# A change to a kernel

A Trainium2 kernel in raw Bass. Each change is traced through the code before it is run; then its result is given, and at the end why.

## The inputs

From the reference program:

~~~python
kernel_name = 'mk_hybrid_d1_jaxref_r8_e87bd2'
~~~

The reference program's inputs, by name, type and shape:

~~~text
L0_attn_a_hidden_state: float32 [1, 1024, 512]
L0_attn_a_wq: float32 [512, 512]
L0_attn_a_bq: float32 [512]
L0_attn_a_wk: float32 [512, 128]
L0_attn_a_bk: float32 [128]
L0_attn_a_wv: float32 [512, 128]
L0_attn_a_bv: float32 [128]
L0_attn_a_wo: float32 [512, 512]
L0_attn_a_bo: float32 [512]
L0_attn_b_scales_q: float32 [4, 4096]
L0_attn_b_scales_k: float32 [4, 1024]
L0_attn_b_scales_v: float32 [4, 1024]
L0_attn_b_scales_o: float32 [32, 512]
L0_attn_b_qw_q: int32 [512, 4096]
L0_attn_b_qw_k: int32 [512, 1024]
L0_attn_b_qw_v: int32 [512, 1024]
L0_attn_b_qw_o: int32 [4096, 512]
L0_ffn_W_base: float32 [512, 512]
L0_ffn_b_base: float32 [512]
L0_ffn_W_router: float32 [8, 512]
L0_ffn_A: float32 [8, 16, 512]
L0_ffn_B: float32 [8, 512, 16]
~~~

## The kernel

This version passes the check below. Parts that the changes do not touch are left out, as marked.

~~~python
from contextlib import ExitStack
import numpy as np
import concourse.bass as bass
from concourse import mybir
P = 128
S = 1024
D = 512
T = S // P
KC = D // P
HALF = S // 2
NH = 32
G = 8
R = NH // G
HD = D // NH
K_PART = (0, 0, 1, 0, 1, 2)
Q_PART = (0, 1, 0, 2, 1, 0)
STACK = HD * len(K_PART)
NEG = 3
KT = S // P
MM = R * (HALF // P) * 2
PTS = 4
VW = 32
TURN_AT = 4
ROWS_AT = (13, 18)
RING = 3
ITEMS = MM + 3
def max_at(k):
    return k + (k >= 4) + (k >= 12) + (k >= 16)
MAX_OF = {max_at(k): k for k in range(MM)}
BW = R * P + 2 * P
BH = R + 1
SC_B = float(P) ** -0.5
ZERO = 8.0
NE = 8
RANK = 16
ER = NE * RANK
SCALING = 2.0
EPS = 1e-5
PSCALE = 2.0 ** 15
XSCALE = 2.0 ** 10
WSCALE = 2.0 ** 12
HEADROOM = 2.0 ** 3
STAGES = 4
CHUNKS = KC + R
FW = KC * D + KC * NE + KC * ER + 2 * D
HALF_D = P // 2
# ... lines 47 to 52 left out
ALU = mybir.AluOpType
ACT = mybir.ActivationFunctionType
AX = mybir.AxisListType
ds = bass.ds
def build(nc, x_d, wq_d, bq_d, wk_d, bk_d, wv_d, bv_d, wo_d, bo_d,
# ... lines 58 to 62 left out
    with ExitStack() as ctx:
        def sb(name, shape, dt=F32):
            return ctx.enter_context(nc.sbuf_tensor(name, shape, dt))
        def sem(name):
            return ctx.enter_context(nc.semaphore(name))
# ... lines 68 to 82 left out
        def ffn_weights(block):
            parts, at = [], 0
            for n in (KC * D, KC * (NE + ER), D, D):
                parts.append(block[:, at:at + n])
                at += n
            wbT_, raT_ = (w.rearrange("p (k n) -> p k n", k=KC) for w in parts[0:2])
            return wbT_, raT_, parts[2], parts[3]
        wbT, raT, bT, bb = ffn_weights(fw[:])
        wrT, aT = raT[:, :, 0:NE], raT[:, :, NE:]
        def scoped(mem, name, shape, dt=F32):
            return mem.enter_context(nc.sbuf_tensor(name, shape, dt))
# ... lines 94 to 119 left out
        with ExitStack() as mem:
            xTh, xTl = (scoped(mem, f"xT{c}", [P, KC, S], F16) for c in "hl")
            qTh, qTl = (scoped(mem, f"qT{c}", [P, 2, R, P], F16) for c in "hl")
            kTh, kTl = (scoped(mem, f"kT{c}", [P, S + P], F16) for c in "hl")
            vh, vl = (scoped(mem, f"v{c}", [P, T + 2, P], F16) for c in "hl")
            cTh, cTl = (scoped(mem, f"cT{c}", [P, R, P], F16) for c in "hl")
# ... lines 126 to 148 left out
        def norm_views(at):
            return (at[:, 0:6 * T].rearrange("p (t n) -> p t n", n=6),
                    at[:, 6 * T:8 * T].rearrange("p (t n) -> p t n", n=2),
                    at[:, 8 * T:14 * T].rearrange("p (n t) -> p n t", t=T))
        def pairs(at):
            return at.rearrange("p (b j n) -> p b j n", b=2, j=2)
        norm_a = norm_views(tmp[:, 2 * D:2 * D + 14 * T])
        norm_b = norm_views(ftmp[:, 4 * D:4 * D + 14 * T])
        norms = (norm_a, norm_b, norm_b, norm_b)
        xh_a = [tmp[:, b * D:b * D + D] for b in range(2)]
        xh_b = [ftmp[:, b * D:b * D + D] for b in range(4)]
        xhs = (xh_a, xh_b, xh_b, xh_b)
        at = 4 * D + 16 * T
        hid, hidT = pairs(ftmp[:, at:at + 4 * P]), pairs(ftmp[:, at + 4 * P:at + 8 * P])
        pick = ftmp[:, at + 8 * P:at + 8 * P + 4 * NE].rearrange("p (j a n) -> p j a n", j=2, a=2)
        def turn_bank(phase, t):
            if phase == 2 and t >= T // 2:
                return 4 + t % 2
            if phase == 3 and t < T // 2:
                return 6 + t % 2
            return t % 2
        BASE = (6, 7, 4, 5)
        def v_slot(t, par):
            return t if t > 1 else t + T * par
        def k_slot(t, par):
            return T - t if par else t
        ps = ctx.enter_context(nc.psum_tensor("ps", [P, 8, 512], F32))
        scratch = nc.dram_tensor("scratch", (5, 3, P, S), BF16, kind="Internal").ap()
        sp_n = nc.dram_tensor("sp_n", (KC, G, BW), F32, kind="Internal").ap()
        so_n = nc.dram_tensor("so_n", (NH, D), F32, kind="Internal").ap()
        top_d = nc.dram_tensor("top_d", (4, G), F32, kind="Internal").ap()
        by_group = "c (g n) -> g c n"
        SCALES = tuple(zip((0, 32, 64, 96), (KC * D, KC * P, KC * P, R * D),
                           (sq_d.rearrange(by_group, g=G), sk_d.rearrange(by_group, g=G), sv_d.rearrange(by_group, g=G),
                            so_d.rearrange("(g c) n -> g c n", g=G)),
                           (sp_n[:, :, 0:R * P].rearrange("c g n -> g c n"),
                            sp_n[:, :, R * P:R * P + P].rearrange("c g n -> g c n"),
                            sp_n[:, :, R * P + P:].rearrange("c g n -> g c n"),
                            so_n.rearrange("(g c) n -> g c n", g=G))))
        s_x = [sem(f"s_x{t}") for t in range(T)]
# ... lines 189 to 274 left out
        def flat(bank, n):
            return ps[:, bank:bank + 2, :].rearrange("p b n -> p (b n)")[:, 0:n]
        def before(g, t, k):
            return (g, t - k) if t >= k else (g - 1, t - k + T)
        def after(g, t):
            return (g, t + 1) if t < T - 1 else (g + 1, 0)
        def exists(g, t):
            return not (isinstance(g, int) and g < 0)
        def steps(step):
            for g in range(G):
                for t in range(T):
                    step(g, t, g % 2)
        block = ctx.enter_context(nc.Block())
        @block.sync
        def _(sp):
# ... lines 290 to 299 left out
            for n, j in enumerate((4, 0, 1, 2, 3)):
# ... lines 301 to 304 left out
                for b in range(len(K_PART)):
                    rows = slice(HD * b, HD * b + HD)
                    dst, part = (ks[rows], K_PART[b]) if j == 4 else (qs[rows, 8 * j:8 * j + 8, :], Q_PART[b])
                    sp.dma_start(dst, scratch[n, part].rearrange("(h d) n -> d h n", d=HD)).then_inc(s_stk[j], 16)
            sp.wait_ge(s_qk, 5)
            sp.wait_ge(s_v, 2)
# ... lines 311 to 324 left out
            for i, (r0, n, _, dst) in enumerate(SCALES):
                sp.wait_ge(s_snn, 2 * i + 2)
                sp.dma_start(dst, sn[r0:r0 + G, 0:n].rearrange("g (c n) -> g c n", c=KC)).then_inc(s_sns, 16)
                sp.dma_start(top_d[i:i + 1, :].rearrange("o g -> g o"), top[r0:r0 + G, 0:1],
                             allow_slow_non_contiguous=True).then_inc(s_sns, 16)
# ... lines 330 to 336 left out
            def load_chunk(g, c):
                if c < KC:
                    for c0, w, w_d in ((0, R * P, qq_d), (R * P, P, qk_d), (R * P + P, P, qv_d)):
                        sp.dma_start(st[:, c % STAGES, c0:c0 + w].bitcast(I32),
                                     w_d[c * P:(c + 1) * P, ds(g * w, w)]).then_inc(s_wl[c], 16)
                    sp.dma_start(scale[:, c % 2, :],
                                 sp_n[c:c + 1, ds(g, 1), :].rearrange("o g n -> (o g n)").partition_broadcast(P)).then_inc(s_wl[c], 16)
                else:
                    h = c - KC
                    sp.dma_start(st[:, c % STAGES, 0:D].bitcast(I32), qo_d[ds(g * (R * P) + h * P, P), :]).then_inc(s_wl[c], 16)
                    sp.dma_start(scale[:, c % 2, 0:D],
                                 so_n[ds(g * R + h, 1), :].rearrange("o n -> (o n)").partition_broadcast(P)).then_inc(s_wl[c], 16)
            load_chunk(0, 0)
            load_chunk(0, 1)
            def natural(b):
                sp.wait_ge(s_fx, 2 * b + 2)
                for n in (2 * b, 2 * b + 1):
                    for f in range(2):
                        sp.dma_start(xnat[f:P:2, n, :],
                                     x[HALF // 8 * (n % 2):HALF // 8 * (n % 2) + HALF // 8, 2 * b + f, :]
                                     ).then_inc(s_nat[b], 16)
# ... lines 358 to 405 left out
            def add_base_bias(buf, phase, bias):
                for t in range(T):
                    pool.wait_ge(s_xh, T * phase + t + 1)
                    pool.tensor_tensor(buf[:, t, :], buf[:, t, :], bias, ALU.add).then_inc(s_xb, 1)
            add_base_bias(x, 1, bb)
            def rope_add(v):
                pool.wait_ge(s_rope, v * 3 + 3)
                pool.tensor_tensor(rc1, rc1, rc2, ALU.add).then_inc(s_rpa, 1)
            def low_part(g, c, par):
                pool.wait_ge(s_wh, g * CHUNKS + c + 1)
                if c < KC:
                    pool.tensor_tensor(wl[:, par, c, :], st[:, c % STAGES, :], wh[:, par, c, :],
                                       ALU.subtract).then_inc(s_wlp, 1)
                else:
                    pool.tensor_tensor(wol[:, par, c - KC, :], st[:, c % STAGES, 0:D], woh[:, par, c - KC, :],
                                       ALU.subtract).then_inc(s_wlp, 1)
            def step(g, t, par):
                last = isinstance(g, int) and g == G - 1
                if not (last and t == T - 1):
                    rope_add(g * T + t + 1)
                if not last:
                    low_part(g + 1, t, 1 - par)
# ... lines 428 to 433 left out
        def _(act):
            def root(phase, half):
                nrm = norms[phase][2]
                c = slice(half * T // 2, (half + 1) * T // 2)
                act.wait_ge(s_st, 2 * phase + half + 1)
                nc.scalar.activation(nrm[:, 1, c], nrm[:, 0, c], ACT.Sqrt).then_inc(s_sq, 1)
            def tokens(phase, *tiles):
                for t in tiles:
                    c = slice(t * P, (t + 1) * P)
                    dst = (xT[:, :, c], xTw[:, :, c], xTh_il[:, :, t // 2, t % 2, :], xT[:, :, c])[phase]
                    act.wait_ge(s_lntr, T * phase + t + 1)
                    nc.scalar.activation(dst, ps[:, turn_bank(phase, t), :].rearrange("p (k n) -> p k n", k=KC),
                                         ACT.Copy, scale=XSCALE if phase == 2 else 1.0).then_inc(s_xt, 1)
            root(0, 0)
            tokens(0, 0, 1, 2, 3)
# ... lines 449 to 462 left out
            def row_copy(v, r, bank):
                g, f = v
                n = (g * 2 + f) * 2 + r
                act.wait_ge(s_rt, n + 1)
                nc.scalar.activation(
                    qs[STACK:STACK + NEG, ds(g * R + 2 * r, 2), f * HALF:(f + 1) * HALF],
                    ps[STACK:STACK + NEG, bank, :].bitcast(BF16).rearrange("p (h n) -> p h n", h=2),
                    ACT.Copy).then_inc(s_rw, 1)
            def o_copy(u):
                act.wait_ge(s_pv, u * KT + KT)
                nc.scalar.activation(osb[:], ps[:, 3, :], ACT.Copy).then_inc(s_ob, 1)
            def exps(g, last, first=False):
                for f in range(2):
                    u = g * 2 + f
                    for e in range(2 * KT):
# ... lines 478 to 483 left out
                        if e == 1 and not (first and f == 0):
                            o_copy(u - 1)
                        if e in (7, 9) and not (last and f == 1):
                            row_copy((g + f, 1 - f), (e - 7) // 2, ROWS_AT[(e - 7) // 2] % RING)
            for r in range(2):
# ... lines 489 to 493 left out
            o_copy(2 * G - 1)
            def high_part(g, c, par):
                act.wait_ge(s_dq, g * CHUNKS + c + 1)
                if c < KC:
                    nc.scalar.activation(wh[:, par, c, :], st[:, c % STAGES, :], ACT.Copy).then_inc(s_wh, 1)
                else:
                    nc.scalar.activation(woh[:, par, c - KC, :], st[:, c % STAGES, 0:D], ACT.Copy).then_inc(s_wh, 1)
            def gate(q, p):
                act.wait_ge(s_fd, q * (T // 2) + p + 1)
                nc.scalar.activation(rts[:, 1, :], rts[:, 0, :], ACT.Exp).then_inc(s_fe, 1)
            def hidden_turned(q, p):
                act.wait_ge(s_ft, q * (T // 2) + p + 1)
                nc.scalar.activation(hidT[:, p % 2].rearrange("p j n -> p (j n)"), ps[:, 2 + p % 2, 0:2 * P],
                                     ACT.Copy).then_inc(s_fc, 1)
            root(1, 0)
            tokens(1, 0, 1, 2, 3)
            root(1, 1)
            gate(0, 0)
            tokens(1, 4, 5, 6, 7)
            high_part(0, 0, 0)
            high_part(0, 1, 0)
            hidden_turned(0, 0)
            gate(0, 1)
            high_part(0, 2, 0)
            high_part(0, 3, 0)
            hidden_turned(0, 1)
            gate(0, 2)
            root(2, 0)
            hidden_turned(0, 2)
            gate(0, 3)
            tokens(2, 0, 1)
            high_part(0, 4, 0)
            high_part(0, 5, 0)
            tokens(2, 2, 3)
            hidden_turned(0, 3)
            high_part(0, 6, 0)
            high_part(0, 7, 0)
            root(2, 1)
            def values(v, par, t):
                act.wait_ge(s_rope, v * 3 + 3)
                nc.scalar.activation(vh[:, v_slot(t, par), :], ps[:, 7, P:2 * P], ACT.Copy,
                                     scale=HEADROOM / (XSCALE * WSCALE)).then_inc(s_vb, 1)
            def turned(v, t, par):
                act.wait_ge(s_qkT, v + 1)
                nc.scalar.activation(qTh[:, t % 2].rearrange("p h n -> p (h n)"), ps[:, 6, :], ACT.Copy,
                                     scale=HEADROOM / (XSCALE * WSCALE)).then_inc(s_qke, 1)
                c = k_slot(t, par) * P
                nc.scalar.activation(kTh[:, c:c + P], ps[:, 7, 0:P], ACT.Copy,
                                     scale=HEADROOM / (XSCALE * WSCALE)).then_inc(s_qke, 1)
            def context_high(g, t):
                u = g * T + t
                if exists(*before(g, t, 1)):
                    act.wait_ge(s_op, u)
                act.wait_ge(s_pvb, u + 1)
                nc.scalar.activation(cTh[:].rearrange("p h n -> p (h n)"), ps[:, 5, :], ACT.Copy,
                                     scale=1.0 / PSCALE).then_inc(s_ch_b, 1)
            def step(g, t, par):
                u = g * T + t
                n = (t + 1) * P
                last = isinstance(g, int) and g == G - 1
                end = last and t == T - 1
                g2, t2 = after(g, t)
                def exponentials(h):
                    if exists(*before(g, t, 1)) is False:
                        act.wait_ge(s_nat[h], 64)
                        act.wait_ge(s_xh, 2 * T + 2 * h + 2)
                    act.wait_ge(s_mxb, u * R + h + 1)
                    nc.scalar.activation(nmb[:, h:h + 1], nmr[:, h:h + 1], ACT.Copy,
                                         scale=factor[:, par, 0:1]).then_inc(s_nb, 1)
                    act.wait_ge(s_nb, u * R + h + 1)
                    nc.scalar.activation(pr[:, h, 0:n], flat(2 * (h % 2), n), ACT.Exp, bias=nmb[:, h:h + 1],
                                         scale=factor[:, par, 0:1], accum_out=den[:, h:h + 1]).then_inc(s_eb, 1)
                def sums(a):
                    act.wait_ge(s_eb, u * R + 2 * a + 2)
                    nc.scalar.activation(sums_scaled[:, 2 * a:2 * a + 2], den[:, 2 * a:2 * a + 2], ACT.Copy,
                                         scale=1.0 / PSCALE).then_inc(s_dn, 1)
                def high(h):
                    if h % 2 == 0:
                        act.wait_ge(s_rd, u * 2 + h // 2 + 1)
                    if exists(*before(g, t, 1)):
                        act.wait_ge(s_tp[h], u * 16)
                    nc.scalar.activation(hl[:, h, 0:n], pr[:, h, 0:n], ACT.Copy,
                                         scale=rden[:, h:h + 1]).then_inc(s_hi, 1)
                exponentials(0)
                exponentials(1)
                sums(0)
                if not end:
                    values(u + 1, par if t < T - 1 else 1 - par, t2)
                high(0)
                high(1)
                if not last:
                    high_part(g + 1, t, 1 - par)
                if not end:
                    turned(u + 1, t2, par if t < T - 1 else 1 - par)
                exponentials(2)
                exponentials(3)
                sums(1)
                if exists(*before(g, t, 1)):
                    context_high(*before(g, t, 1))
                high(2)
                high(3)
            values(0, 0, 0)
            tokens(2, 4, 5)
            turned(0, 0, 0)
            tokens(2, 6, 7)
            steps(step)
            root(3, 0)
            context_high(G - 1, T - 1)
            tokens(3, 0, 1, 2, 3)
            root(3, 1)
            gate(1, 0)
            tokens(3, 4, 5, 6, 7)
            hidden_turned(1, 0)
# ... lines 607 to 612 left out
        def _(dve):
            links = [0]
            def link(ins):
                ins.then_inc(s_dve, 1)
                links[0] += 1
                dve.wait_ge(s_dve, links[0])
            def statistics(phase, src, *tiles):
                for t in tiles:
                    nc.vector.bn_stats(norms[phase][0][:, t, :], src[:, t, :]).then_inc(s_bn, 1)
# ... lines 622 to 635 left out
            def normal(phase, src, *tiles):
                mv, nrm = norms[phase][1:3]
                slots = xhs[phase]
                for t in tiles:
                    i = T * phase + t
                    if t >= len(slots) or phase == 2:
                        dve.wait_ge(s_lntr, i - len(slots) + 1)
                    nc.vector.tensor_scalar(slots[t % len(slots)], src[:, t, :], mv[:, t, 0:1], nrm[:, 5, t:t + 1],
                                            ALU.subtract, ALU.mult).then_inc(s_xh, 1)
# ... lines 645 to 653 left out
            def q_parts(n):
                dve.wait_ge(s_q32, 2 * n + 2)
                if n >= 1:
                    dve.wait_ge(s_p2, n)
                    dve.wait_ge(s_p3, n)
                nc.vector.tensor_tensor(r32, q32, parts[:, n % 2, 0, :], ALU.subtract).then_inc(s_r1, 1)
                dve.wait_ge(s_r1, n + 1)
                dve.wait_ge(s_p2, n + 1)
                nc.vector.tensor_tensor(parts[:, n % 2, 2, :], r32, parts[:, n % 2, 1, :], ALU.subtract).then_inc(s_p3, 1)
# ... lines 663 to 674 left out
            def normalise_scales():
                dve.wait_ge(s_sn, 16 * 4)
                for i, (r0, n, _, _) in enumerate(SCALES):
                    rows = slice(r0, r0 + G)
                    nc.vector.tensor_reduce(top[rows, 0:1], sn[rows, 0:n], AX.X, ALU.max,
                                            apply_absolute_value=True).then_inc(s_snn, 1)
                    dve.wait_ge(s_snn, 2 * i + 1)
                    link(nc.vector.tensor_scalar(top[rows, 0:1], top[rows, 0:1], 1e-30, None, ALU.max))
                    link(nc.vector.reciprocal(top[rows, 1:2], top[rows, 0:1]))
                    nc.vector.tensor_scalar(sn[rows, 0:n], sn[rows, 0:n], top[rows, 1:2], WSCALE,
                                            ALU.mult, ALU.mult).then_inc(s_snn, 1)
            def weight(n):
                dve.wait_ge(s_wt, n + 1)
                src = ps[:, 2 * (n % 2), :]
                if n < KC:
                    dst = wbT[:, n, :]
                elif n == KC:
                    dst, src = aT, src.rearrange("p (k n) -> p k n", k=KC)
                elif n == KC + 1:
                    dst = bT
                else:
                    dst, src = wrT, src[:, 0:KC * NE].rearrange("p (k n) -> p k n", k=KC)
                nc.vector.tensor_copy(dst, src).then_inc(s_we, 1)
            def maxima(u, f, k0, k1, bank):
                for k in range(k0, k1):
                    dve.wait_ge(s_mm, u * MM + k + 1)
                    nc.vector.tensor_reduce(mx[:, f, k // 2, k % 2:k % 2 + 1], ps[:, bank(k), :], AX.X,
                                            ALU.max).then_inc(s_mx, 1)
# ... lines 703 to 715 left out
            def normalise(g, f):
                u = g * 2 + f
                dve.wait_ge(s_ot, u + 1)
                o = ps[:, TURN_AT % RING, :].rearrange("p (t j w) -> p t j w", t=4, j=R)
                nc.vector.reciprocal(rc[:], o[:, :, :, HD]).then_inc(s_rec, 1)
                dve.wait_ge(s_rec, u + 1)
                nc.vector.tensor_tensor(
                    oall[:, 4 * f:4 * f + 4, ds(g * (R * HD), R * HD)].rearrange("p t (j d) -> p t j d", j=R),
                    o[:, :, :, 0:HD], rc[:].unsqueeze(3).broadcast_to([P, 4, R, HD]), ALU.mult).then_inc(s_on, 1)
            def in_ring(k):
                return max_at(k) % RING
            def group_a(g, last, first=False):
                for f in range(2):
                    u = g * 2 + f
# ... lines 730 to 757 left out
            def attended(*tiles):
                for i in tiles:
                    dve.wait_ge(s_wom, i + 1)
                    dve.wait_ge(s_xb, i + 1)
                    nc.vector.tensor_tensor(x[:, i, :], x[:, i, :], ps[:, BASE[i % 4], :], ALU.add).then_inc(s_xa, 1)
                    dve.wait_ge(s_xa, i + 1)
                    statistics(1, x, i)
            def route(q, p):
# ... lines 766 to 796 left out
                ins.then_inc(s_hw, 1)
            def dequantise(g, c):
                if c < KC:
                    dve.wait_ge(s_wl[c], g * 64 + 64)
                    w, sc = st[:, c % STAGES, :], scale[:, c % 2, :]
                else:
                    dve.wait_ge(s_wl[c], g * 32 + 32)
                    w, sc = st[:, c % STAGES, 0:D], scale[:, c % 2, 0:D]
                nc.vector.scalar_tensor_tensor(w, w.bitcast(I32), -ZERO, sc, ALU.add, ALU.mult).then_inc(s_dq, 1)
            def mixed(q, buf, *tiles):
                for t in tiles:
                    i = T * q + t
                    dve.wait_ge(s_fy, i + 1)
                    dve.wait_ge(s_xb, T * (q + 1) + t + 1)
                    nc.vector.tensor_tensor(buf[:, t, :], buf[:, t, :], ps[:, BASE[t % 4], :], ALU.add).then_inc(s_fx, 1)
                    if q == 0:
                        dve.wait_ge(s_fx, i + 1)
                        statistics(2, x, t)
            def low_tokens(*tiles):
                for t in tiles:
                    dve.wait_ge(s_xt, 2 * T + t + 1)
                    nc.vector.scalar_tensor_tensor(xTl_il[:, :, t // 2, t % 2, :],
                                                   ps[:, turn_bank(2, t), :].rearrange("p (k n) -> p k n", k=KC), XSCALE,
                                                   xTh_il[:, :, t // 2, t % 2, :], ALU.mult, ALU.subtract).then_inc(s_xl, 1)
            attended(0, 1, 2, 3)
# ... lines 822 to 830 left out
            route(0, 0)
            dequantise(0, 0)
            dequantise(0, 1)
            route(0, 1)
            mixed(0, x, 0, 1)
            dequantise(0, 2)
            dequantise(0, 3)
            route(0, 2)
            mixed(0, x, 2, 3)
            scales(2, 0)
            normal(2, x, 0, 1, 2, 3)
            dequantise(0, 4)
            dequantise(0, 5)
            route(0, 3)
            mixed(0, x, 4, 5)
            low_tokens(0, 1)
            dequantise(0, 6)
            dequantise(0, 7)
            low_tokens(2, 3)
            mixed(0, x, 6, 7)
            scales(2, 1)
            def values_low(v, par, t):
                dve.wait_ge(s_vb, v + 1)
                slot = v_slot(t, par)
                nc.vector.scalar_tensor_tensor(vl[:, slot, :], ps[:, 7, P:2 * P], HEADROOM / (XSCALE * WSCALE),
                                               vh[:, slot, :], ALU.mult, ALU.subtract).then_inc(s_vl, 1)
            def rope_cos(v, t):
                dve.wait_ge(s_pj, v + 1)
                if not (isinstance(v, int) and v == 0):
                    dve.wait_ge(s_qkT, v)
                nc.vector.tensor_tensor(rc1.rearrange("p (h a d) -> p h a d", h=BH, a=2),
                                        rotary_in().rearrange("p h (a d) -> p h a d", a=2),
                                        cos[:, t:t + 1, :].unsqueeze(2).broadcast_to([P, BH, 2, HALF_D]),
                                        ALU.mult).then_inc(s_rope, 1)
            def rotary_in():
                return ps[:, 6:8, :].rearrange("p b n -> p (b n)")[:, 0:BH * P].rearrange("p (h d) -> p h d", h=BH)
            def rope_sin(t):
                sn = sin[:, t:t + 1, :].broadcast_to([P, BH, HALF_D])
                o = rc2.rearrange("p (h d) -> p h d", h=BH)
                nc.vector.scalar_tensor_tensor(o[:, :, 0:HALF_D], rotary_in()[:, :, HALF_D:], -1.0, sn,
                                               ALU.mult, ALU.mult).then_inc(s_rope, 1)
                nc.vector.tensor_tensor(o[:, :, HALF_D:], rotary_in()[:, :, 0:HALF_D], sn, ALU.mult).then_inc(s_rope, 1)
            def maximum(u, h, n):
                dve.wait_ge(s_sc, u * R + h + 1)
                nc.vector.tensor_reduce(nmr[:, h:h + 1], flat(2 * (h % 2), n), AX.X, ALU.max, negate=True).then_inc(s_mxb, 1)
            def group_factor(g, par):
                nc.vector.tensor_copy(factor[:, par, :], factors[:, ds(g, 1), :].rearrange("p o a -> p (o a)")).then_inc(s_fcr, 1)
            def invert(u, a):
                dve.wait_ge(s_dn, u * 2 + a + 1)
                nc.vector.reciprocal(rden[:, 2 * a:2 * a + 2], sums_scaled[:, 2 * a:2 * a + 2]).then_inc(s_rd, 1)
            def low(u, h, n):
                dve.wait_ge(s_hi, u * R + h + 1)
                nc.vector.scalar_tensor_tensor(hl[:, h, n:2 * n], pr[:, h, 0:n], rden[:, h:h + 1], hl[:, h, 0:n],
                                               ALU.mult, ALU.subtract).then_inc(s_lo, 1)
            def turned(v, t, par):
                dve.wait_ge(s_qke, v * 2 + 2)
                nc.vector.scalar_tensor_tensor(qTl[:, t % 2].rearrange("p h n -> p (h n)"), ps[:, 6, :],
                                               HEADROOM / (XSCALE * WSCALE), qTh[:, t % 2].rearrange("p h n -> p (h n)"),
                                               ALU.mult, ALU.subtract).then_inc(s_ql, 1)
                c = slice(k_slot(t, par) * P, (k_slot(t, par) + 1) * P)
                nc.vector.scalar_tensor_tensor(kTl[:, c], ps[:, 7, 0:P], HEADROOM / (XSCALE * WSCALE), kTh[:, c],
                                               ALU.mult, ALU.subtract).then_inc(s_ql, 1)
            def add(v, t, par):
                dve.wait_ge(s_op, v + 1)
                if isinstance(v, int) and v < T:
                    for b in (t // 2,) if t < 5 else (2, 3):
                        dve.wait_ge(s_nat[b], 64)
                nc.vector.scalar_tensor_tensor(xnat[:, t, :], ps[:, 4, :], factor[:, par, 1:2], xnat[:, t, :],
                                               ALU.mult, ALU.add).then_inc(s_xo, 1)
            def context_low(g, t):
                u = g * T + t
                dve.wait_ge(s_ch_b, u + 1)
                nc.vector.scalar_tensor_tensor(cTl[:].rearrange("p h n -> p (h n)"), ps[:, 5, :], 1.0 / PSCALE,
                                               cTh[:].rearrange("p h n -> p (h n)"),
                                               ALU.mult, ALU.subtract).then_inc(s_cx, 1)
            def step(g, t, par):
                u = g * T + t
                n = (t + 1) * P
                last = isinstance(g, int) and g == G - 1
                end = last and t == T - 1
                g2, t2 = after(g, t)
                one, two = before(g, t, 1), before(g, t, 2)
                if exists(*one):
                    low(u - 1, 2, (one[1] + 1) * P)
                if t == 0:
                    dve.wait_ge(s_fcr, g + 1)
                maximum(u, 0, n)
                if exists(*one):
                    low(u - 1, 3, (one[1] + 1) * P)
                if not last:
                    dequantise(g + 1, t)
                if not end:
                    rope_cos(u + 1, t2)
                    rope_sin(t2)
                maximum(u, 1, n)
                invert(u, 0)
                if not end:
                    values_low(u + 1, par if t < T - 1 else 1 - par, t2)
                maximum(u, 2, n)
                low(u, 0, n)
                maximum(u, 3, n)
                if not end:
                    turned(u + 1, t2, par if t < T - 1 else 1 - par)
                else:
                    final_statistics(0, 1)
                low(u, 1, n)
                invert(u, 1)
                if exists(*two):
                    add(u - 2, two[1], par if t >= 2 else 1 - par)
                if exists(*one):
                    context_low(*one)
                if t == T - 1 and not last:
                    group_factor(g + 1, 1 - par)
            def final_statistics(*tiles):
                for t in tiles:
                    dve.wait_ge(s_xo, (G - 1) * T + t + 1)
                    statistics(3, xnat, t)
            dve.wait_ge(s_tab, 48)
            link(nc.vector.tensor_copy(mask[:], mask32))
            dve.wait_ge(s_top, 16)
            nc.vector.scalar_tensor_tensor(factors[:, :, 0], tops[:, 0, :], SC_B / (HEADROOM * HEADROOM), tops[:, 1, :],
                                           ALU.mult, ALU.mult)
            nc.vector.scalar_tensor_tensor(factors[:, :, 1], tops[:, 2, :], 1.0 / (HEADROOM * WSCALE), tops[:, 3, :],
                                           ALU.mult, ALU.mult).then_inc(s_fct, 1)
            dve.wait_ge(s_fct, 1)
# ... lines 956 to 983 left out
        def _(pe):
            mm = nc.tensor.matmul
            def tokens(phase, *tiles):
                slots = xhs[phase]
                for t in tiles:
                    i = T * phase + t
                    pe.wait_ge(s_xh, i + 1)
                    if i >= 2:
                        pe.wait_ge(s_xt, i - 1)
                    if phase == 2 and t in (4, 5):
                        pe.wait_ge(s_fx, t + 3)
                    elif phase == 2 and t >= 2:
                        pe.wait_ge(s_xl, t - 1)
                    elif phase == 3 and t in (4, 5):
                        pe.wait_ge(s_eb, G * T * R)
                    for k in range(KC):
                        ins = nc.tensor.transpose(ps[:, turn_bank(phase, t), k * P:(k + 1) * P],
                                                  slots[t % len(slots)][:, k * P:(k + 1) * P], ident[:])
                    ins.then_inc(s_lntr, 1)
# ... lines 1003 to 1022 left out
            def weight(n):
# ... lines 1024 to 1040 left out
                ins.then_inc(s_wt, 1)
            def maximum(g, f, k, bank):
                h, qt, kh = k // 8, k // 2 % 4, k % 2
                mm(ps[:, bank, :], qs[0:STACK, ds(g * R + h, 1), f * HALF + qt * P:f * HALF + (qt + 1) * P],
                   ks[0:STACK, ds(g, 1), kh * HALF:(kh + 1) * HALF], start=True, stop=True).then_inc(s_mm, 1)
            def bank_free(u, at):
                at -= RING
                if at < 0:
                    at, u = {0: MM + 1, 1: MM + 2, 2: MM}[at + RING], u - 1
                if at == TURN_AT:
                    pe.wait_ge(s_on, u)
                elif at in ROWS_AT:
                    pe.wait_ge(s_rw, u * 2 + 3 + ROWS_AT.index(at))
                else:
                    pe.wait_ge(s_mx, (u + 2) * MM + MAX_OF[at] + 1)
            def maxima(g, f, k0, k1):
                for k in range(k0, k1):
                    bank_free(g * 2 + f - 2, max_at(k))
                    maximum(g, f, k, max_at(k) % RING)
            def rows(g, f, r, bank):
                u = g * 2 + f
                if r == 0:
                    pe.wait_ge(s_ch, u * 5 + 5)
                for i in range(8):
                    ins = nc.tensor.transpose(ps[STACK:STACK + NEG, bank, :].bitcast(BF16)[:, i * P:(i + 1) * P],
                                              mparts[:, 8 * r + i, 0:NEG], identb[:])
                ins.then_inc(s_rt, 1)
            def scores(g, f, kt, r, first=False):
                u = g * 2 + f
                if kt == 0 and r == 0:
                    pe.wait_ge(s_rw, u * 2 + 2)
                if not (first and kt == 0):
                    pe.wait_ge(s_ex, u * (2 * KT) + 2 * kt + r - 1)
                for j in range(2):
                    ins = mm(ps[:, 4 + 2 * r + j, :], ks[0:STACK + NEG, ds(g, 1), kt * P:(kt + 1) * P],
                             qs[0:STACK + NEG, ds(g * R + 2 * r + j, 1), f * HALF:(f + 1) * HALF],
                             start=True, stop=True)
                ins.then_inc(s_sT, 1)
# ... lines 1079 to 1091 left out
            def turn(u):
                pe.wait_ge(s_ob, u + 1)
                for i in range(4):
                    ins = nc.tensor.transpose(ps[:, TURN_AT % RING, i * P:(i + 1) * P], osb[:, i * P:(i + 1) * P], ident[:])
                ins.then_inc(s_ot, 1)
            def group_a(g, last, first=False):
                for f in range(2):
                    u = g * 2 + f
# ... lines 1100 to 1165 left out
            def attended(*tiles):
                for i in tiles:
                    b, f = i // 2, i % 2
                    if i >= 4:
                        pe.wait_ge(s_xa, i - 3)
                    for c in range(4):
                        ins = mm(ps[:, BASE[i % 4], :], oall[:, 4 * f + c, b * P:(b + 1) * P], wo[:, c, :],
                                 start=(c == 0), stop=(c == 3))
                    ins.then_inc(s_wom, 1)
# ... lines 1175 to 1180 left out
            def mixture(q, weights, src, between):
                wb, ra, wbt, _ = weights
                def hidden(p):
                    if p >= 2:
                        pe.wait_ge(s_fc, q * (T // 2) + p - 1)
                    elif q == 1:
                        pe.wait_ge(s_eb, G * T * R)
                    for j in range(2):
                        t = 2 * p + j
                        pe.wait_ge(s_xt, T * (2 * q + 1) + t + 1)
                        for k in range(KC):
                            ins = mm(ps[:, 2 + p % 2, j * (NE + ER):(j + 1) * (NE + ER)], src[:, k, t * P:(t + 1) * P],
                                     ra[:, k, :], start=(k == 0), stop=(k == KC - 1))
                    ins.then_inc(s_fh, 1)
                def base(t):
                    if t >= 4:
                        pe.wait_ge(s_fx, T * q + t - 3)
                    elif q == 0:
                        pe.wait_ge(s_xa, t + 5)
                    elif t < 2:
                        pe.wait_ge(s_xt, 3 * T + 4)
                    else:
                        pe.wait_ge(s_xo, G * T)
                    for k in range(KC):
                        mm(ps[:, BASE[t % 4], :], src[:, k, t * P:(t + 1) * P], wb[:, k, :], start=(k == 0), stop=False)
                def turn_hidden(p):
                    pe.wait_ge(s_hw, q * (T // 2) + p + 1)
                    for j in range(2):
                        ins = nc.tensor.transpose(ps[:, 2 + p % 2, j * P:(j + 1) * P], hid[:, p % 2, j, :], ident[:])
                    ins.then_inc(s_ft, 1)
                def low_rank(p):
                    pe.wait_ge(s_fc, q * (T // 2) + p + 1)
                    for j in range(2):
                        mm(ps[:, BASE[(2 * p + j) % 4], :], hidT[:, p % 2, j, :], wbt,
                           start=False, stop=True).then_inc(s_fy, 1)
# ... lines 1216 to 1232 left out
            def products(out, left, right, start, stop):
                for i, ((lh, ll), (rh, rl)) in enumerate(zip(left, right)):
                    mm(out, lh, rh, start=(start and i == 0), stop=False)
                    mm(out, lh, rl, start=False, stop=False)
                    ins = mm(out, ll, rh, start=False, stop=(stop and i == len(left) - 1))
                return ins
            def project(v, t, half, par):
                c = slice(t * P, (t + 1) * P)
                c0, c1 = ((0, R * P), (R * P, BW))[half]
                return products(ps[:, 6 + half, 0:c1 - c0], [(xTh[:, k, c], xTl[:, k, c]) for k in range(KC)],
                                [(wh[:, par, k, c0:c1], wl[:, par, k, c0:c1]) for k in range(KC)], True, True)
            def project_all(v, g, t, par):
                if t == 0:
                    pe.wait_ge(s_wlp, g * CHUNKS + KC)
                if isinstance(v, int) and v < T:
                    pe.wait_ge(s_xl, 2 * (t // 2) + 2)
                project(v, t, 1, par)
                project(v, t, 0, par).then_inc(s_pj, 1)
            def turn_b(v):
                pe.wait_ge(s_rpa, v + 1)
                pe.wait_ge(s_vl, v + 1)
                for h in range(BH):
                    dst = ps[:, 6, h * P:(h + 1) * P] if h < R else ps[:, 7, 0:P]
                    ins = nc.tensor.transpose(dst, rc1[:, h * P:(h + 1) * P], ident[:])
                ins.then_inc(s_qkT, 1)
            def output(v, heads, par):
                ins = products(ps[:, 4, :], [(cTh[:, h, :], cTl[:, h, :]) for h in heads],
                               [(woh[:, par, h, :], wol[:, par, h, :]) for h in heads], 0 in heads, R - 1 in heads)
                if R - 1 in heads:
                    ins.then_inc(s_op, 1)
            def output_first(g, t, par):
                u = g * T + t
                pe.wait_ge(s_cx, u + 1)
                if exists(*before(g, t, 1)):
                    pe.wait_ge(s_xo, u)
                else:
                    pe.wait_ge(s_xl, T)
                if t == 0:
                    pe.wait_ge(s_wlp, g * CHUNKS + CHUNKS)
                output(u, (0, 1), par)
            def output_second(g, t, par):
                output(g * T + t, (2, 3), par)
            def keys(g, t, h, par):
                u = g * T + t
                n = (t + 1) * P
                if h >= 2:
                    pe.wait_ge(s_eb, u * R + h - 1)
                elif exists(*before(g, t, 1)):
                    pe.wait_ge(s_eb, u * R + h - 1)
                b = 2 * (h % 2)
                for c in range(0, n, 512):
                    w = min(512, n - c)
                    at = c + (k_slot(t, par) * P if par else 0)
                    diag = (c == 0) if par else (c + w == n)
                    ins = products(ps[:, b + c // 512, 0:w], [(qTh[:, t % 2, h, :], qTl[:, t % 2, h, :])],
                                   [(kTh[:, at:at + w], kTl[:, at:at + w])], True, not diag)
                    if diag:
                        d = 0 if par else w - P
                        ins = mm(ps[:, b + c // 512, d:d + P], identb[:], mask[:], start=False, stop=True)
                ins.then_inc(s_sc, 1)
            def values(g, t, par):
                u = g * T + t
                for h in range(R):
                    pe.wait_ge(s_tp[h], u * 16 + 16)
                if exists(*before(g, t, 1)):
                    pe.wait_ge(s_cx, u)
                else:
                    pe.wait_ge(s_xl, T)
                buf = hlT[t % 2]
                for k in range(t + 1):
                    slot = v_slot(t - k if par else k, par)
                    hi, lo = buf[:, :, k, :], buf[:, :, t + 1 + k, :]
                    out = ps[:, 5, :].rearrange("p (h n) -> p h n", h=R)
                    mm(out, vh[:, slot, :], hi, start=(k == 0), stop=False)
                    mm(out, vl[:, slot, :], hi, start=False, stop=False)
                    ins = mm(out, vh[:, slot, :], lo, start=False, stop=(k == t))
                ins.then_inc(s_pvb, 1)
            def step(g, t, par):
                u = g * T + t
                last = isinstance(g, int) and g == G - 1
                end = last and t == T - 1
                one, two = before(g, t, 1), before(g, t, 2)
                pe.wait_ge(s_ql, u * 2 + 2)
                keys(g, t, 0, par)
                if not end:
                    project_all(u + 1, *after(g, t), par if t < T - 1 else 1 - par)
                keys(g, t, 1, par)
                if exists(*two):
                    output_first(*two, par if t >= 2 else 1 - par)
                keys(g, t, 2, par)
                if exists(*two):
                    output_second(*two, par if t >= 2 else 1 - par)
                keys(g, t, 3, par)
                if not end:
                    turn_b(u + 1)
                if exists(*one):
                    values(*one, par if t >= 1 else 1 - par)
            project_all(0, 0, 0, 0)
            tokens(2, 4, 5)
            turn_b(0)
            tokens(2, 6, 7)
            steps(step)
            output_first(G - 1, T - 2, (G - 1) % 2)
            output_second(G - 1, T - 2, (G - 1) % 2)
            values(G - 1, T - 1, (G - 1) % 2)
            tokens(3, 0, 1, 2, 3)
            output_first(G - 1, T - 1, (G - 1) % 2)
            output_second(G - 1, T - 1, (G - 1) % 2)
            mixture(1, (wbT, raT, bT, bb), xT, False)
_INS = ['L0_attn_a_hidden_state', 'L0_attn_a_wq', 'L0_attn_a_bq', 'L0_attn_a_wk', 'L0_attn_a_bk', 'L0_attn_a_wv',
        'L0_attn_a_bv', 'L0_attn_a_wo', 'L0_attn_a_bo', 'L0_attn_b_scales_q', 'L0_attn_b_scales_k',
        'L0_attn_b_scales_v', 'L0_attn_b_scales_o', 'L0_attn_b_qw_q', 'L0_attn_b_qw_k', 'L0_attn_b_qw_v',
        'L0_attn_b_qw_o', 'L0_ffn_W_base', 'L0_ffn_b_base', 'L0_ffn_W_router', 'L0_ffn_A', 'L0_ffn_B']
def constants():
    f = np.float32
    inv = f(1.0) / np.power(f(10000.0), np.arange(0, P, 2, dtype=f) / f(P))
    ang = np.arange(S, dtype=f)[:, None] * inv
    cos = np.concatenate([np.cos(ang), np.cos(ang)], axis=1).astype(f)
    sin = np.concatenate([-np.sin(ang), np.sin(ang)], axis=1).astype(f)
    mask = np.where(np.tril(np.ones((P, P), bool)), 0.0, -3e38).astype(f)
    return {"ident": np.eye(P, dtype=f), "cos": cos, "sin": sin, "mask": mask}
def kernel(**inputs):
    import concourse.bacc as _bacc
# ... lines 1356 to 1358 left out
    for name, a in [(n, inputs[n]) for n in _INS] + list(constants().items()):
        a = np.ascontiguousarray(a)
        arrays[f"in_{name}_dram"] = a
        args.append(nc.dram_tensor(f"in_{name}_dram", a.shape, mybir.dt.from_np(a.dtype), kind="ExternalInput").ap())
    args.append(nc.dram_tensor("out_0_dram", (1, S, D), F32, kind="ExternalOutput").ap())
    build(nc, *args)
    r = _run(nc, [arrays], core_ids=[0])
    return r.results[0]["out_0_dram"]
~~~

## The check

Each version is built for the chip and then run in the instruction-level simulator with its race detector on. The run must end, and the outputs must be finite and agree with the reference within bounds. A version can fail by a data race, a semaphore race, a deadlock, NaN or inf, wrong values, a read of memory that it has not written, or a refusal by the build. The simulator fills memory that was never written with NaN and refuses most reads of bytes that still belong to an earlier tile. The race detector takes semaphore waits and drains, with what follows from them, as order. Queue order serves between TensorE's matmuls and transposes, except in the row-tile case below; on another engine it does not order a compute instruction's write after an earlier compute instruction's read, whatever the distance. It also counts as data races, when nothing orders them, two engines on one PSUM bank and 32-partition quadrant, reads included; two matmuls from different row tiles of one tiling mode into one bank and quadrant; and two Pool instructions in which different Q7 cores both read or both write the same 16 partitions, the cores being counted from each operand's start partition. A wait on an engine's compute instruction covers its earlier compute instructions. Most reads of SBUF or PSUM bytes last written under another tensor's name are refused, padding included.

## Change 1, to the kernel above

~~~diff
--- before.py
+++ after.py
@@ -170,6 +170,8 @@
         BASE = (6, 7, 4, 5)
         def v_slot(t, par):
             return t if t > 1 else t + T * par
+        def turned_banks(t):
+            return (1, 3) if 1 <= t <= T // 2 else (6, 7)
         def k_slot(t, par):
             return T - t if par else t
         ps = ctx.enter_context(nc.psum_tensor("ps", [P, 8, 512], F32))
@@ -535,10 +537,10 @@
                                      scale=HEADROOM / (XSCALE * WSCALE)).then_inc(s_vb, 1)
             def turned(v, t, par):
                 act.wait_ge(s_qkT, v + 1)
-                nc.scalar.activation(qTh[:, t % 2].rearrange("p h n -> p (h n)"), ps[:, 6, :], ACT.Copy,
+                nc.scalar.activation(qTh[:, t % 2].rearrange("p h n -> p (h n)"), ps[:, turned_banks(t)[0], :], ACT.Copy,
                                      scale=HEADROOM / (XSCALE * WSCALE)).then_inc(s_qke, 1)
                 c = k_slot(t, par) * P
-                nc.scalar.activation(kTh[:, c:c + P], ps[:, 7, 0:P], ACT.Copy,
+                nc.scalar.activation(kTh[:, c:c + P], ps[:, turned_banks(t)[1], 0:P], ACT.Copy,
                                      scale=HEADROOM / (XSCALE * WSCALE)).then_inc(s_qke, 1)
             def context_high(g, t):
                 u = g * T + t
@@ -884,11 +886,11 @@
                                                ALU.mult, ALU.subtract).then_inc(s_lo, 1)
             def turned(v, t, par):
                 dve.wait_ge(s_qke, v * 2 + 2)
-                nc.vector.scalar_tensor_tensor(qTl[:, t % 2].rearrange("p h n -> p (h n)"), ps[:, 6, :],
+                nc.vector.scalar_tensor_tensor(qTl[:, t % 2].rearrange("p h n -> p (h n)"), ps[:, turned_banks(t)[0], :],
                                                HEADROOM / (XSCALE * WSCALE), qTh[:, t % 2].rearrange("p h n -> p (h n)"),
                                                ALU.mult, ALU.subtract).then_inc(s_ql, 1)
                 c = slice(k_slot(t, par) * P, (k_slot(t, par) + 1) * P)
-                nc.vector.scalar_tensor_tensor(kTl[:, c], ps[:, 7, 0:P], HEADROOM / (XSCALE * WSCALE), kTh[:, c],
+                nc.vector.scalar_tensor_tensor(kTl[:, c], ps[:, turned_banks(t)[1], 0:P], HEADROOM / (XSCALE * WSCALE), kTh[:, c],
                                                ALU.mult, ALU.subtract).then_inc(s_ql, 1)
             def add(v, t, par):
                 dve.wait_ge(s_op, v + 1)
@@ -917,12 +919,16 @@
                 maximum(u, 0, n)
                 if exists(*one):
                     low(u - 1, 3, (one[1] + 1) * P)
-                if not last:
+                sooner = 1 <= t <= T // 2
+                if sooner:
+                    maximum(u, 1, n)
+                elif not last:
                     dequantise(g + 1, t)
                 if not end:
                     rope_cos(u + 1, t2)
                     rope_sin(t2)
-                maximum(u, 1, n)
+                if not sooner:
+                    maximum(u, 1, n)
                 invert(u, 0)
                 if not end:
                     values_low(u + 1, par if t < T - 1 else 1 - par, t2)
@@ -933,6 +939,8 @@
                     turned(u + 1, t2, par if t < T - 1 else 1 - par)
                 else:
                     final_statistics(0, 1)
+                if sooner and not last:
+                    dequantise(g + 1, t)
                 low(u, 1, n)
                 invert(u, 1)
                 if exists(*two):
@@ -1248,11 +1256,12 @@
                     pe.wait_ge(s_xl, 2 * (t // 2) + 2)
                 project(v, t, 1, par)
                 project(v, t, 0, par).then_inc(s_pj, 1)
-            def turn_b(v):
+            def turn_b(v, t):
                 pe.wait_ge(s_rpa, v + 1)
                 pe.wait_ge(s_vl, v + 1)
                 for h in range(BH):
-                    dst = ps[:, 6, h * P:(h + 1) * P] if h < R else ps[:, 7, 0:P]
+                    q, k = turned_banks(t)
+                    dst = ps[:, q, h * P:(h + 1) * P] if h < R else ps[:, k, 0:P]
                     ins = nc.tensor.transpose(dst, rc1[:, h * P:(h + 1) * P], ident[:])
                 ins.then_inc(s_qkT, 1)
             def output(v, heads, par):
@@ -1314,7 +1323,7 @@
                 one, two = before(g, t, 1), before(g, t, 2)
                 pe.wait_ge(s_ql, u * 2 + 2)
                 keys(g, t, 0, par)
-                if not end:
+                if not end and (t == 0 or t > T // 2):
                     project_all(u + 1, *after(g, t), par if t < T - 1 else 1 - par)
                 keys(g, t, 1, par)
                 if exists(*two):
@@ -1324,12 +1333,14 @@
                     output_second(*two, par if t >= 2 else 1 - par)
                 keys(g, t, 3, par)
                 if not end:
-                    turn_b(u + 1)
+                    turn_b(u + 1, after(g, t)[1])
                 if exists(*one):
                     values(*one, par if t >= 1 else 1 - par)
+                if t < T // 2:
+                    project_all(u + 2, g, t + 2, par)
             project_all(0, 0, 0, 0)
             tokens(2, 4, 5)
-            turn_b(0)
+            turn_b(0, 0)
             tokens(2, 6, 7)
             steps(step)
             output_first(G - 1, T - 2, (G - 1) % 2)
~~~

### Trace

1. The hunks in order.
   - `turned_banks(t)`: new helper, banks (1, 3) for t = 1..4, otherwise (6, 7).
   - ACT `turned`: reads those banks into `qTh`, `kTh`; `s_qke` unchanged.
   - DVE `turned`: same banks into `qTl`, `kTl`; `s_ql` unchanged.
   - DVE `step`, first part: for t = 1..4 `maximum(u, 1, n)` moves ahead of the rotary work, and `dequantise(g + 1, t)` leaves that place.
   - DVE `step`, second part: for t = 1..4 `dequantise(g + 1, t)` now follows `turned(u + 1, ...)`; it touches `st`, `scale`, `s_wl`, `s_dq`.
   - PE `turn_b(v, t)`: transposes go to the chosen banks.
   - PE `step`: `project_all(u + 1)` stays for t = 0, 5, 6, 7; `project_all(u + 2, g, t + 2, par)` is added at the end for t = 0..3. Banks 6, 7, semaphore `s_pj`.
   - The prologue passes `turn_b(0, 0)`.

2. Coverage of projections. T = 8. Step 0 projects tiles 1 and 2; steps 1, 2, 3 project 3, 4, 5; step 4 none; steps 5, 6, 7 project 6, 7 and the next group's 0. Each tile is projected once and in order, so `s_pj` reaches v + 1 exactly with tile v. In the last group step 7 has `end` true and the added call stops at t = 3. The `s_wlp` wait under `if t == 0` still goes with tile 0.

3. Are banks 6 and 7 free for the early projection? At the end of step 0 (u = 0) they hold tile 1. `turn_b(1, 1)` has already done `pe.wait_ge(s_rpa, 2)` and `pe.wait_ge(s_vl, 2)`. The Pool add behind `s_rpa` waits `s_rope` at 6, all three DVE rotary reads; `s_vl` follows `values_low`, which waited `s_vb`, the ACT copy. Every reader of tile 1 has finished, and its transposes went to banks 1 and 3. At step 4, `turn_b` for tile 5 writes 6 and 7 after the same two waits. At step 5 the projection comes after `pe.wait_ge(s_ql, u * 2 + 2)`, which follows both `turned` reads of tile 5. No overlap is found.

4. Banks 1 and 3 against the scores. `keys` uses `b = 2 * (h % 2)` and bank `b + c // 512`. In steps 0..3 n is 128..512, hence banks 0 and 2 only, while `turn_b` writes 1 and 3. In step 4 n = 640 and `keys` writes bank 1 from h = 0, after `s_ql` at 2u + 2 has covered the reads of tile 4's transposes. Entering step 0 from a previous step 7, `keys(.., 1, ..)` waits `s_eb` at 4u, so every earlier exponential has read its bank. In group 0, bank 1 was last read by `low_tokens(2, 3)`, earlier on DVE than the `s_ql` increments of `turned(0)` that PE waits on; bank 3 was last read by `hidden_turned(0, 3)`, on which `low_rank(3)` waits through `s_fc`. Closed.

5. `rc1` reuse: `rope_cos(v)` still does `dve.wait_ge(s_qkT, v)`, so the transposes of the previous tile have read `rc1`. A projection two tiles ahead raises `s_pj` early but does not let DVE overwrite `rc1` early. The early `s_xl` waits are 4, 4, 6, 6 for v = 2, 3, 4, 5; the first is met by `low_tokens(0, 1)` and `(2, 3)` before the loop. From step 1 on, `values` has already waited `s_xl` at 8. Part of the DVE prologue is left out, but the passing code needs the same 8 at step 1.

6. The earlier `maximum(u, 1, n)`: it waits `s_sc` at 4u + 2. PE needs only `keys` 0 and 1 for that, since the projection no longer stands between them for t = 1..4. `keys` 1 waits `s_eb` at 4u, from the previous step's exponentials, whose maxima DVE has issued already. No cycle arises there.

7. The moved `dequantise`: who waits on it? Its increment is `.then_inc(s_dq, 1)`. The printed waiter is ACT `high_part(g, c, par)`: `act.wait_ge(s_dq, g * CHUNKS + c + 1)`, with CHUNKS = KC + R = 8. The ACT step, not reordered by the diff, runs `high(0)`, `high(1)`, then `high_part(g + 1, t, 1 - par)`, then `turned(u + 1, ...)`.
   - g = 0, t = 0: `sooner` is false, so `dequantise(1, 0)` is in its old place. Eight from group 0 plus this make `s_dq` 9, which meets ACT's wait for 8 + 0 + 1 = 9. Step 0 proceeds.
   - g = 0, t = 1, u = 1: ACT's `high_part(1, 1, 1)` waits `s_dq` at 8 + 1 + 1 = 10. `dequantise(1, 1)` would bring 10, but DVE now issues it after `turned(2, 2, 0)`.

8. What does DVE `turned(2, 2, 0)` wait on? `dve.wait_ge(s_qke, v * 2 + 2)` = 6. The increments come from ACT `turned`, two per tile: tiles 0 and 1 have given 4. The two for tile 2 stand in ACT step 1 behind `high_part(1, 1, 1)`. So ACT holds at `s_dq` 10 before it can issue `turned(2)`, and DVE holds at `s_qke` 6 before it can issue `dequantise(1, 1)`.

9. Could another instruction break the ring? The visible adders to `s_dq` are the `dequantise` calls, all on DVE in program order; the next is the blocked one. `s_qke` is raised only in ACT `turned`. The Trainium skill gives ACT and DVE strict FIFO queues, so neither skips past its waiting instruction. For t = 1, `last` is false, so both calls are really issued. DVE's earlier waits in step 1 can be met: `low(1, 0)` needs ACT `high(0)`, ahead of `high_part`. `maximum(1, 3)` waits `s_sc` at 8; PE's `keys` 3 needs `s_eb` at 6, from ACT exponentials 0 and 1, also ahead. Both engines therefore arrive and stop.

10. The rest stops behind them: PE step 2 waits `s_ql` at 6, from DVE `turned(2)`, and Pool `low_part(1, 1)` waits `s_wh` from the blocked ACT copy. The bank changes and early projections gave no race in the steps reached. The cycle is independent of timing and is met at the second step of group 0. The forecast is a hang between ACT `high_part` and DVE `turned`.

Verdict before the run: it deadlocks (chance of passing: 2 in 100).

### Result

The version deadlocked.

~~~text
DeadlockException: Deadlock detected!
simulate(): machine quiescent with 38 timeline(s) still parked — deadlock:
  core 0 I-10530: parked on SemWait { wait: SyncWait { sync_type: semaphore, id: 212, ant_name: Some("s_qk_lo"), wait_mode: sem_ge_imm, wait_value: Some(6), wait_reg: None }, receive_overhead_ns: 12 }
  core 0 I-1168: parked on SemWait { wait: SyncWait { sync_type: semaphore, id: 180, ant_name: Some("s_wh"), wait_mode: sem_ge_imm, wait_value: Some(10), wait_reg: None }, receive_overhead_ns: 35 }
  core 0 I-2091: parked on SemWait { wait: SyncWait { sync_type: semaphore, id: 183, ant_name: Some("s_dq"), wait_mode: sem_ge_imm, wait_value: Some(10), wait_reg: None }, receive_overhead_ns: 8 }
[cut]
~~~

## Trying a fix

Steps 7 and 8 found it: `s_dq` at 10 is ACT's `high_part(1, 1, 1)`; step 10 gives `s_wh` at 10 and PE's 6, likely `s_ql` printed as `s_qk_lo`. The cut hides DVE's line. ACT must issue `turned` before `high_part`, keeping the moved `dequantise`.

~~~diff
--- before.py
+++ after.py
@@ -584,8 +584,8 @@
                 high(0)
                 high(1)
+                if not end:
+                    turned(u + 1, t2, par if t < T - 1 else 1 - par)
                 if not last:
                     high_part(g + 1, t, 1 - par)
-                if not end:
-                    turned(u + 1, t2, par if t < T - 1 else 1 - par)
                 exponentials(2)
                 exponentials(3)
~~~

ACT `turned(2)` needs only PE's `turn_b`, which rests on exponentials 0 and 1 and the rotary work, so `s_qke` reaches 6, DVE passes and `dequantise(1, 1)` feeds `high_part`. Pool issues `rope_add(u + 1)` before `low_part`, so the later `s_wh` closes no printed ring. All counts stay. The risk is a left-out wait on the sync queue that expects `s_dq` or `s_wlp` earlier; bank reuse looks ordered. Chance of passing: 85 in 100.

The patched version passed the check.

The run confirms that ACT's `turned` ahead of `high_part` breaks the ring; the patched version was not run on a chip. The patch cures the fault and keeps the whole change. It gives up the earlier place of `high_part` in steps 0, 5, 6 and 7 too, where `dequantise` had not moved. The cause's "step 10 gives `s_wh` at 10" is inexact: step 10 names that wait without its count. No other place needs mending.

## Why change 1 failed

The rule that decides comes from the code and the Trainium skill: ACT and DVE queues are strict FIFO, so nothing behind an unmet wait issues. Before the change, DVE issued `dequantise` ahead of its `turned`, in the same order in which ACT ran `high_part` and its own `turned`, so neither engine held what the other needed. The waits are real semaphore waits on in-order queues, so a chip would hang too.

The trace in hindsight. The forecast was right, by the true cause. Steps 7 and 8 decided it, and they hold, as does step 9, which shows that both engines reach their waits. Step 5 leans partly on left-out DVE prologue lines for `s_xl` at 8, and says so. The failing run stops too early to test steps 3 to 6 beyond the first steps; the patched version keeps those banks and early projections and passed the check in the simulator.

To carry over. When an instruction is moved behind a wait on one in-order engine, find the engine that waits for its increment, and check that the increment feeding the crossed wait does not depend on that waiter, whether by standing behind it in its queue or through waits on other engines.
